# A change to a kernel

A Trainium2 kernel in raw Bass. Each change is traced through the code before it is run; then its result is given, and at the end why.

## The inputs

From the reference program:

~~~python
kernel_name = 'mk_recurrent_d1_jaxref_r4_b70172'
_drawn_inputs = setup_inputs
def setup_inputs(seed: int=0):
    np.random.seed(seed)
    _w = jnp.asarray
    def _L0_attn_setup():
        import jax, jax.numpy as jnp
        import numpy as np
        NUM_HEADS = 16
        key = jax.random.key(seed)
        ks = jax.random.split(key, 11)
        B, S, D = (4, 256, 256)
        M = 128
        hd = D // NUM_HEADS
        s = 0.02
        return {'x': jax.random.normal(ks[0], (B, S, D), jnp.float32), 'Wq': jax.random.normal(ks[1], (D, D), jnp.float32) * s, 'bq': jax.random.normal(ks[2], (D,), jnp.float32) * s, 'Wk': jax.random.normal(ks[3], (D, D), jnp.float32) * s, 'bk': jax.random.normal(ks[4], (D,), jnp.float32) * s, 'Wv': jax.random.normal(ks[5], (D, D), jnp.float32) * s, 'bv': jax.random.normal(ks[6], (D,), jnp.float32) * s, 'Wo': jax.random.normal(ks[7], (D, D), jnp.float32) * s, 'bo': jax.random.normal(ks[8], (D,), jnp.float32) * s, 'rel_k': jax.random.normal(ks[9], (2 * M + 1, hd), jnp.float32), 'rel_v': jax.random.normal(ks[10], (2 * M + 1, hd), jnp.float32)}
    _L0_attn_in = _L0_attn_setup()
    def _L0_ffn_setup():
        import jax, jax.numpy as jnp
        import numpy as np
        D = 256
        H = 1024
        E = 8
        B, N = (2, 512)
        key = jax.random.key(seed)
        ks = jax.random.split(key, 5)
        x = jax.random.normal(ks[0], (B, N, D), dtype=jnp.float32)
        W1 = jax.random.normal(ks[1], (E, D, H), dtype=jnp.float32) / np.sqrt(D)
        W2 = jax.random.normal(ks[2], (E, H, D), dtype=jnp.float32) / np.sqrt(H)
        Wg = jax.random.normal(ks[3], (D, E), dtype=jnp.float32) / np.sqrt(D)
        bg = jax.random.normal(ks[4], (E,), dtype=jnp.float32) * 0.01
        return {'x': x, 'W1': W1, 'W2': W2, 'Wg': Wg, 'bg': bg}
    _L0_ffn_in = _L0_ffn_setup()
    _d = {'L0_attn_x': _L0_attn_in['x'], 'L0_attn_Wq': _L0_attn_in['Wq'], 'L0_attn_bq': _L0_attn_in['bq'], 'L0_attn_Wk': _L0_attn_in['Wk'], 'L0_attn_bk': _L0_attn_in['bk'], 'L0_attn_Wv': _L0_attn_in['Wv'], 'L0_attn_bv': _L0_attn_in['bv'], 'L0_attn_Wo': _L0_attn_in['Wo'], 'L0_attn_bo': _L0_attn_in['bo'], 'L0_attn_rel_k': _L0_attn_in['rel_k'], 'L0_attn_rel_v': _L0_attn_in['rel_v'], 'L0_ffn_W1': _L0_ffn_in['W1'], 'L0_ffn_W2': _L0_ffn_in['W2'], 'L0_ffn_Wg': _L0_ffn_in['Wg'], 'L0_ffn_bg': _L0_ffn_in['bg']}
    _x0 = _d['L0_attn_x']
    _d['L0_attn_x'] = jax.random.normal(jax.random.fold_in(jax.random.key(seed), 1), (2, 2048, 256), dtype=_x0.dtype)
    del _x0
    return _d
def setup_inputs(seed=0):
    import zlib
    import numpy as np
    out = dict(_drawn_inputs(seed))
    spreads = {}
    factors = {'L0_attn_Wq': 4.998,
     'L0_attn_bq': 8.0,
     'L0_attn_Wk': 8.0,
     'L0_attn_bk': 64.0,
     'L0_attn_Wv': 8.0,
     'L0_attn_bv': 25.07,
     'L0_attn_bo': 7.984,
     'L0_attn_rel_k': 4.4,
     'L0_ffn_bg': 7.518}
    for name, (base, spread) in spreads.items():
        noise = np.random.default_rng([zlib.crc32(name.encode()), seed]).standard_normal(out[name].shape)
        drawn = base * np.exp(spread * noise) if base else spread * noise
        out[name] = jnp.asarray(drawn.astype(out[name].dtype))
    for name, factor in factors.items():
        out[name] = (out[name] * factor).astype(out[name].dtype)
    return out
~~~

## The kernel

This version passes the check below. Parts that the changes do not touch are left out, as marked.

~~~python
from contextlib import ExitStack
import concourse.bass as bass
from concourse import mybir
F32 = mybir.dt.float32
BF16 = mybir.dt.bfloat16
I32 = mybir.dt.int32
ALU = mybir.AluOpType
ACT = mybir.ActivationFunctionType
AX_X = mybir.AxisListType.X
P = 128
B, S, D = 2, 2048, 256
HEADS, HD = 16, 16
NBH = HEADS * B
NB = S // P
TILES = B * S // P
DC = D // P
M = 128
NE, FF = 8, 1024
FC = FF // P
XT = TILES + NE - 1
# ... lines 21 to 26 stand in the diff
SHIFTS = 6
ALLROWS = ROWS + SHIFTS
BAND = 3 * P
RELS = 2 * M + 1
WIN = 4 * P
NEARW = 2 * M
CH = 4
CW = S // CH
# ... lines 35 to 42 stand in the diff
    out = []
    for b in blocks:
# ... lines 45 to 49 left out
def wait(eng, sem, value):
    if not (isinstance(value, int) and value <= 0):
        eng.wait_ge(sem, value)
def chain(eng, sem):
    count = [0]
# ... lines 55 to 59 left out
def project(nc, io, dram, con, lg_all):
    CT = 4
# ... lines 62 to 68 left out
    with ExitStack() as ctx:
        def sb(name, shape, dt):
            return ctx.enter_context(nc.sbuf_tensor(name, shape, dt))
        def sem(name):
            return ctx.enter_context(nc.semaphore(name))
# ... lines 74 to 85 left out
        xn = [sb(f"xn{h}", [P, CT, D], F32) for h in range(2)]
# ... lines 87 to 103 left out
        ident_set = sem("ident_set")
# ... lines 105 to 124 left out
        xn_v = dram["xn"].rearrange("(t p) d -> p t d", p=P)
# ... lines 126 to 318 left out
                            mm = nc.tensor.transpose(tp[k % 2][:, d * P:(d + 1) * P], xn[half][:, k, d * P:(d + 1) * P], con["ident"][:, :])
# ... lines 320 to 354 left out
        def sb(name, shape, dt):
            return ctx.enter_context(nc.sbuf_tensor(name, shape, dt))
        def sem(name):
            return ctx.enter_context(nc.semaphore(name))
# ... lines 359 to 362 left out
        before = sb("before", [P, P], BF16)
# ... lines 364 to 370 left out
        base = sb("base", [P, TILES, NE], F32)
# ... lines 372 to 374 left out
        first = sb("first", [P, NE], F32)
# ... lines 376 to 448 left out
def attend(nc, io, dram, con, pos_i, attn):
    with ExitStack() as ctx:
        def sb(name, shape, dt):
            return ctx.enter_context(nc.sbuf_tensor(name, shape, dt))
        def sem(name):
            return ctx.enter_context(nc.semaphore(name))
        def two(name, shape, dt):
            return [sb(f"{name}{i}", shape, dt) for i in range(2)]
        q_front = two("q_front", [ROWS, S], BF16)
        k_front = two("k_front", [ROWS, S], BF16)
        q_back = two("q_back", [ALLROWS, S], BF16)
        k_left = two("k_left", [ALLROWS, S], BF16)
        k_right = two("k_right", [ALLROWS, S], BF16)
# ... lines 462 to 489 stand in the diff
        prel = ctx.enter_context(nc.psum_tensor("prel", [P, 512], F32))
        pband = ctx.enter_context(nc.psum_tensor("pband", [P, 512], F32))
        psmall = ctx.enter_context(nc.psum_tensor("psmall", [P, 512], F32))
        pnear = psmall[:, 0:NEARW]
        prow = psmall[0:SHIFTS, NEARW:512].bitcast(BF16)
        const_in = sem("const_in")
        const_set = sem("const_set")
# ... lines 497 to 500 left out
        v_in = sem("v_in")
        v_built = sem("v_built")
        s1_mm = sem("s1_mm")
        s1_used = sem("s1_used")
        r_mm = sem("r_mm")
        r_evac = sem("r_evac")
        ends_done = sem("ends_done")
        sides_done = sem("sides_done")
        rel_out = [sem(f"rel_out{r}") for r in range(4)]
# ... lines 510 to 521 stand in the diff
        exp_done = sem("exp_done")
        pv_done = sem("pv_done")
        bandT_mm = sem("bandT_mm")
        bandT_evac = sem("bandT_evac")
# ... lines 526 to 533 stand in the diff
        norm_done = sem("norm_done")
        row_in = [sem(f"row_in{i}") for i in range(2)]
        sorted_out = [sem(f"sorted_out{i}") for i in range(2)]
        class Step:
            def __init__(self, hb, off):
                self.dn, self.s = divmod(off, NB)
                self.hb = hb
                self.par = self.dn % 2
                self.head = hb + self.dn // 2
                self.n = hb * 2 + self.dn
                self.r, self.g = divmod(self.s, CH)
                self.valid = not isinstance(hb, int) or 0 <= self.n < NBH
            def count(self, per, more):
                return self.sum(2 * per, self.dn * per + more)
            def count2(self, per, more):
                return self.sum(per, self.dn // 2 * per + more)
            def sum(self, per, more):
                return self.hb * per + more if more else (self.hb - 1) * per + per
        def at_start(hb):
            return isinstance(hb, int) and hb == 0
        def at_end(hb):
            return isinstance(hb, int) and hb == HEADS - 1
        def loop(eng, step):
            for off in range(-NB, 2 * NB):
                step(0, off)
            with eng.Fori(1, HEADS - 1) as hb:
                for off in range(2 * NB):
# ... lines 561 to 573 stand in the diff
                def step(hb, off):
                    if at_start(hb) and off == 1 - NB:
                        sp.dma_start(rv_ends[:, 0, :], io["rel_v"][0, :].partition_broadcast(P)).then_inc(const_in, 16)
                        sp.dma_start(rv_ends[:, 1, :], io["rel_v"][2 * M, :].partition_broadcast(P)).then_inc(const_in, 16)
                        sp.wait_ge(const_set, 1)
                        sp.dma_start(rv_win[:, 0, 0:HD], io["rel_v"][0, :].partition_broadcast(P)).then_inc(const_in, 16)
# ... lines 580 to 586 stand in the diff
                            wait(sp, s1_mm, x.count(64, -64))
                            sp.dma_start(q_front[x.par][:, :], pair_rows(q_tab, x)).then_inc(qf_in[x.par], 16)
                            sp.dma_start(k_front[x.par][:, :], pair_rows(k_tab, x)).then_inc(kf_in[x.par], 16)
                    if off % NB == 2:
                        x = Step(hb, off)
                        if x.valid:
                            wait(sp, st_mm, x.count(64, -64))
# ... lines 594 to 609 stand in the diff
                    x = Step(hb, off + LAG_R - 7)
# ... lines 611 to 617 stand in the diff
                        if r == 0:
                            sp.dma_start(band[x.par][:, 0, P:BAND], sheared(dram["rel"], x.par, 0, 1, WIN, WIN - 1, 2 * P, BAND - P)[:, 0, :]).then_inc(rel_in[x.par][r], 16)
                        if r == 3:
                            sp.dma_start(band[x.par][:, NB - 1, 0:BAND - P], sheared(dram["rel"], x.par, NB - 1, 1, WIN, WIN - 1, P, BAND - P)[:, 0, :]).then_inc(rel_in[x.par][r], 16)
                    z = Step(hb, off - 13)
# ... lines 623 to 626 left out
                    x = Step(hb, off + LAG_R - 3)
                    r = x.r
                    if x.valid:
                        sp.wait_ge(sides_done, x.count(4, r + 1))
# ... lines 631 to 636 stand in the diff
                    return bass.AP(tensor=t.tensor, offset=t.offset + (par * NB + s) * P * width + first,
                                   ap=[[step_p, P], [P * width, count], [1, length]])
                loop(sp, step)
            @block.gpsimd
# ... lines 641 to 663 stand in the diff
                    return nc.gpsimd.tensor_tensor(dst, src, zero[:, :, :], ALU.add)
# ... lines 665 to 678 stand in the diff
                        k = y.count(20, 5 * y.r)
# ... lines 680 to 688 stand in the diff
                        pool.wait_ge(shift_link, k + 1)
                        copied(t[:, :, :, 0], sh[:, :, :]).then_inc(shift_link, 1)
                        pool.wait_ge(shift_link, k + 2)
                        nc.gpsimd.tensor_tensor(sh[:, :, :], sh[:, :, :], t[:, :, :, 0], ALU.subtract).then_inc(shift_link, 1)
                        pool.wait_ge(shift_link, k + 3)
                        copied(t[:, :, :, 1], sh[:, :, :]).then_inc(shift_link, 1)
                        pool.wait_ge(shift_link, k + 4)
# ... lines 696 to 701 stand in the diff
                        ends = rel[x.r % 2][:, :, M:M + RELS:RELS - 1]
                        copied(rel_ends[x.par][:, 4 * x.r:4 * x.r + 4, 0:2], ends).then_inc(ends_done, 1)
# ... lines 704 to 721 stand in the diff
            @block.tensor
            def _(pe):
                def step(hb, off):
                    a = Step(hb, off)
                    t = Step(hb, off - LAG_T)
                    x = Step(hb, off + LAG_R)
# ... lines 728 to 734 stand in the diff
                        if w.valid:
                            wait(pe, winT_evac, w.count(16, w.s + 1))
                        for g in range(CH):
                            mm = nc.tensor.transpose(prow[0:SHIFTS, g * P:(g + 1) * P], shb[y.r % 2][:, g, :], con["ident_bf"][:, :])
                        mm.then_inc(rows_tp, 1)
                    def turn_back():
# ... lines 741 to 787 stand in the diff
                    for u in range(CH):
                        if a.valid:
                            if a.s == 0 and u == 0:
# ... lines 791 to 826 stand in the diff
                        wait(pe, winT_evac, t.count(16, t.s))
                        if off % CH == 1 and y.valid:
                            pe.wait_ge(rows_copied, y.count(4, y.r + 1))
# ... lines 830 to 846 stand in the diff
                for p in range(2):
                    nc.vector.memset(k_left[p][ROWS:ALLROWS, :], 0.0).then_inc(shift_set, 1)
                    nc.vector.memset(k_right[p][ROWS:ALLROWS, :], 1.0).then_inc(shift_set, 1)
                dve.wait_ge(shift_set, 4)
# ... lines 851 to 867 stand in the diff
                        nc.vector.tensor_tensor(lm[:, :, :], lm[:, :, :], rel_ends[last.par][:, four, :], ALU.add).then_inc(max_link, 1)
# ... lines 869 to 893 stand in the diff
                                    ins = nc.vector.tensor_tensor_reduce(dst, src, dst, 1.0, LOWEST, ALU.add, ALU.max, peak)
# ... lines 895 to 902 stand in the diff
                    if o.s == NB - 1 and o.valid:
                        back = prel[:, :].rearrange("p (r g d) -> p r g d", r=CH, g=CH)
                        rv = rden[:, :].rearrange("p (r g) -> p r g", r=CH)
                        dve.wait_ge(back_mm, o.count(1, 1))
# ... lines 907 to 909 left out
                        nc.vector.tensor_tensor(dst, back[:, :, :, 0:HD], rv.unsqueeze(3).to_broadcast([P, CH, CH, HD]), ALU.mult).then_inc(norm_done, 1)
                loop(dve, step)
# ... lines 912 to 932 stand in the diff
                            before = Step(hb, off + LAG_R - 8)
                            wait(act, rel_out[before.r], before.count(16, 16) if before.valid else 0)
                            wait(act, ends_done, x.count(4, x.r - 1))
# ... lines 936 to 966 stand in the diff
        def sb(name, shape, dt):
            return ctx.enter_context(nc.sbuf_tensor(name, shape, dt))
        def sem(name):
            return ctx.enter_context(nc.semaphore(name))
        def two(name, shape, dt):
            return [sb(f"{name}{i}", shape, dt) for i in range(2)]
# ... lines 973 to 983 left out
        px = ctx.enter_context(nc.psum_tensor("px", [P, 512], F32))
        ph = [ctx.enter_context(nc.psum_tensor(f"ph{i}", [P, 512], F32)) for i in range(2)]
        pt = [ctx.enter_context(nc.psum_tensor(f"pt{i}", [P, 512], F32)) for i in range(2)]
        py = ctx.enter_context(nc.psum_tensor("py", [P, 512], F32))
# ... lines 988 to 1011 left out
        with nc.Block() as block:
            @block.sync
            def _(sp):
# ... lines 1015 to 1046 left out
                        mm = nc.tensor.transpose(pa[h][:, d * P:(d + 1) * P], at[h][:, d * P:(d + 1) * P], con["ident"][:, :])
# ... lines 1048 to 1069 left out
                        mm = nc.tensor.transpose(px[:, d * P:(d + 1) * P], xs[h][:, d * P:(d + 1) * P], con["ident"][:, :])
# ... lines 1071 to 1084 left out
                        mm = nc.tensor.transpose(pt[half][:, k * P:(k + 1) * P], hid[h][:, j * P:(j + 1) * P], con["ident"][:, :])
# ... lines 1086 to 1195 left out
    GROUP = 4
    GROUPS = TILES // GROUP
    with ExitStack() as ctx:
        def sb(name, shape, dt):
            return ctx.enter_context(nc.sbuf_tensor(name, shape, dt))
        def sem(name):
            return ctx.enter_context(nc.semaphore(name))
# ... lines 1203 to 1249 left out
        return nc.dram_tensor(name, shape, dt, kind="Internal").ap()
    dram = dict(
        q_stack=scratch("q_stack", [HEADS, ROWS, B * S], BF16),
        k_stack=scratch("k_stack", [HEADS, ROWS, B * S], BF16),
        v=scratch("v_pairs", [NBH, P, NB, HD], F32),
        rel=scratch("rel_scores", [2, NB, P, WIN], F32),
        band_p=scratch("band_probs", [2, NB, P, BAND], F32),
        xn=scratch("x_norm", [TILES * P, D], F32),
# ... lines 1258 to 1261 left out
        def sb(name, shape, dt):
            return ctx.enter_context(nc.sbuf_tensor(name, shape, dt))
        con = dict(ident=sb("ident", [P, P], F32), ident_bf=sb("ident_bf", [P, P], BF16), rel_k=sb("rel_k", [ROWS, RELS], BF16))
# ... lines 1265 to 1298 left out
~~~

## The check

Each version is built for the chip and then run in the instruction-level simulator with its race detector on. The run must end, and the outputs must be finite and agree with the reference within bounds. A version can fail by a data race, a semaphore race, a deadlock, NaN or inf, wrong values, a read of memory that it has not written, or a refusal by the build. The simulator fills memory that was never written with NaN and refuses most reads of bytes that still belong to an earlier tile.

## Change 1, to the kernel above

~~~diff
--- before.py
+++ after.py
@@ -21,6 +21,7 @@
 EPS = 1e-5
 SCALE = HD ** -0.5
 LOWEST = -3.0e38
+NO_KEY = -1.0e9
 QTERM = (0, 0, 0, 1, 1, 2)
 KTERM = (0, 1, 2, 0, 1, 0)
 ROWS = len(QTERM) * HD
@@ -35,8 +36,6 @@
 LAG_R = 14
 LAG_T = 18
 LAG_O = LAG_T + 5
-def order(s):
-    return s // CH + CH * (s % CH)
 def band_blocks(i):
     return [j for j in (i - 1, i, i + 1) if 0 <= j < NB]
 def runs(blocks):
@@ -462,28 +461,27 @@
         rel = two("rel", [P, CH, WIN], F32)
         band = two("band", [P, NB, BAND], F32)
         pwin = two("pwin", [P, CH, NEARW], F32)
-        band_T = two("band_T", [P, CH, BAND], F32)
-        pwin_T = two("pwin_T", [P, CH, NEARW], F32)
-        clip_T = sb("clip_T", [P, CH, 2, P], F32)
-        clip_mask = sb("clip_mask", [P, 2, P], F32)
-        far_T = two("far_T", [P, CH, CW], F32)
-        v_raw = sb("v_raw", [P, NB, HD], F32)
+        pwin_T = sb("pwin_T", [P, 2, S], F32)
+        clip_T = sb("clip_T", [P, 2 * (NB - 1), P], F32)
+        clip_mask = sb("clip_mask", [P, 2, P], BF16)
+        probs_T = two("probs_T", [P, S], F32)
         v_far = [two(f"v_far{k}", [P, NB, 32], F32) for k in range(2)]
         v_near = two("v_near", [P, NB, 32], F32)
         rv_ends = sb("rv_ends", [P, 2, HD], F32)
         rv_win = sb("rv_win", [P, CH, 32], F32)
-        part = two("part", [P, NB, 3, CH], F32)
+        part = sb("part", [P, NB, 3, CH], F32)
         lm = sb("lm", [P, CH, 3], F32)
         rmax = two("rmax", [P, NB], F32)
-        negm = two("negm", [P, NB], F32)
         rel_ends = two("rel_ends", [P, NB, 3], F32)
         sh = sb("sh", [P, CH, 2], F32)
         shb = two("shb", [P, CH, SHIFTS], BF16)
-        outT = sb("outT", [P, CW], F32)
         rden = sb("rden", [P, NB], F32)
         zero = sb("zero", [P, CH, 2], F32)
-        neg_scale = sb("neg_scale", [P, 1], F32)
-        row = two("row", [P, D], F32)
+        outT = pwin_T[:, 0, S - CW:S]
+        v_raw = pwin_T[:, 1, S - CW:S - CW + NB * HD].rearrange("p (i d) -> p i d", d=HD)
+        GROUP = CH * WIN // D
+        rows = [rel[p][:, :, :].rearrange("p g w -> p (g w)").rearrange("p (t d) -> p t d", d=D) for p in range(2)]
+        FIRST_ROW = 23
         ps1 = [ctx.enter_context(nc.psum_tensor(f"ps1_{i}", [P, 512], F32)) for i in range(2)]
         pst = [ctx.enter_context(nc.psum_tensor(f"pst{i}", [P, 512], F32)) for i in range(2)]
         pout = ctx.enter_context(nc.psum_tensor("pout", [P, 512], F32))
@@ -510,12 +508,11 @@
         rel_in = [[sem(f"rel_in{p}{r}") for r in range(4)] for p in range(2)]
         max_link = sem("max_link")
         rmax_ready = sem("rmax_ready")
-        negm_ready = sem("negm_ready")
         shift_link = sem("shift_link")
         shift_ready = sem("shift_ready")
         rows_tp = sem("rows_tp")
         rows_copied = sem("rows_copied")
-        band_exp = sem("band_exp")
+        band_ready = sem("band_ready")
         prob_out = [sem(f"prob_out{r}") for r in range(4)]
         win_in = [sem(f"win_in{i}") for i in range(2)]
         st_mm = sem("st_mm")
@@ -526,8 +523,8 @@
         winT_mm = sem("winT_mm")
         winT_evac = sem("winT_evac")
         clip_ready = sem("clip_ready")
-        clip_used = sem("clip_used")
-        band_pv = sem("band_pv")
+        near_pv = sem("near_pv")
+        all_pv = sem("all_pv")
         out_evac = sem("out_evac")
         back_mm = sem("back_mm")
         den_ready = sem("den_ready")
@@ -561,13 +558,17 @@
                     step(hb, off)
             for off in range(2 * NB + LAG_O):
                 step(HEADS - 1, off)
-        def far_pieces(j, g):
+        def pieces(j, g, kinds):
             blocks = range(CH * g, CH * g + CH)
-            out = []
-            for right, sel in ((1, [i for i in blocks if i <= j - 2]), (0, [i for i in blocks if i >= j + 2])):
-                if sel:
-                    out.append((right, (sel[0] - CH * g) * P, (sel[-1] + 1 - CH * g) * P))
-            return out
+            sel = dict(left=[i for i in blocks if i >= j + 2], right=[i for i in blocks if i <= j - 2],
+                       near=[i for i in blocks if abs(i - j) <= 1])
+            return [(kind, (sel[kind][0] - CH * g) * P, (sel[kind][-1] + 1 - CH * g) * P) for kind in kinds if sel[kind]]
+        FAR = ("right", "left")
+        ALL = ("near", "right", "left")
+        def near_columns(j):
+            bl = band_blocks(j)
+            return bl[0] * P, (bl[-1] + 1) * P
+        CONSTS = 18
         with nc.Block() as block:
             @block.sync
             def _(sp):
@@ -580,7 +581,7 @@
                         sp.dma_start(rv_win[:, 1, 0:HD], io["rel_v"][0:M, :]).then_inc(const_in, 16)
                         sp.dma_start(rv_win[:, 2, 0:HD], io["rel_v"][M:2 * M, :]).then_inc(const_in, 16)
                         sp.dma_start(rv_win[:, 3, 0:HD], io["rel_v"][2 * M, :].partition_broadcast(P)).then_inc(const_in, 16)
-                        sp.wait_ge(const_set, 22)
+                        sp.wait_ge(const_set, CONSTS + 2)
                     if off % NB == 0:
                         x = Step(hb, off + NB)
                         if x.valid:
@@ -594,16 +595,25 @@
                             sp.dma_start(q_back[x.par][0:ROWS, :], pair_rows(q_tab, x)).then_inc(back_in[x.par], 16)
                             sp.dma_start(k_left[x.par][0:ROWS, :], pair_rows(k_tab, x)).then_inc(back_in[x.par], 16)
                             sp.dma_start(k_right[x.par][0:ROWS, :], pair_rows(k_tab, x)).then_inc(back_in[x.par], 16)
+                    if off % NB == 4:
+                        x = Step(hb, off)
+                        if x.valid:
+                            wait(sp, near_pv, x.count(2, -2))
                             wait(sp, v_built, x.count(1, 0))
-                            sp.dma_start(v_raw[:, :, :], v_tab[x.n]).then_inc(v_in, 16)
-                    if at_end(hb) and off < TILES:
-                        wait(sp, sorted_out[off % 2], 16 * (off // 2))
-                        sp.dma_start(row[off % 2][:, :], dram["xn"][off * P:(off + 1) * P, :]).then_inc(row_in[off % 2], 16)
+                            sp.dma_start(v_raw, v_tab[x.n]).then_inc(v_in, 16)
+                    tok = off - FIRST_ROW + 1
+                    if at_end(hb) and 0 <= tok < TILES and tok % GROUP == 0:
+                        k = tok // GROUP
+                        if k < 2:
+                            sp.wait_ge(rel_out[2 + k], NBH * 16)
+                        else:
+                            sp.wait_ge(sorted_out[k % 2], 16 * GROUP * (k // 2))
+                        sp.dma_start(rows[k % 2], xn_v[:, tok:tok + GROUP, :]).then_inc(row_in[k % 2], 16)
                     if off % CH != 1:
                         return
                     y = Step(hb, off - 9)
                     if y.valid:
-                        sp.wait_ge(band_exp, y.count(16, 4 * y.r + 4))
+                        sp.wait_ge(band_ready, y.count(16, 4 * y.r + 4))
                         wait(sp, win_in[y.r % 2], y.count(32, 16 * (y.r // 2 + 1) - 32))
                         sp.dma_start(dram["band_p"][y.par, 4 * y.r:4 * y.r + 4].rearrange("s p w -> p s w"),
                                      band[y.par][:, 4 * y.r:4 * y.r + 4, :]).then_inc(prob_out[y.r], 16)
@@ -611,7 +621,7 @@
                     r = x.r
                     if x.valid:
                         sp.wait_ge(rel_out[r], x.count(16, 16))
-                        wait(sp, bandT_mm, x.count(16, 4 * r + 4 - 32))
+                        wait(sp, bandT_mm, x.count(16, min(4 * r + 5, NB) - 32))
                         wait(sp, prob_out[r], x.count(16, -16))
                         s0, s1 = 4 * r + (r == 0), 4 * r + 4 - (r == 3)
                         sp.dma_start(band[x.par][:, s0:s1, :], sheared(dram["rel"], x.par, s0, s1 - s0, WIN, WIN - 1, P, BAND)).then_inc(rel_in[x.par][r], 16)
@@ -631,6 +641,7 @@
                         wait(sp, rel_in[x.par][r], x.count2(32 if r in (0, 3) else 16, 0))
                         sp.dma_start(dram["rel"][x.par, 4 * r:4 * r + 4].rearrange("s p w -> p s w"), rel[r % 2][:, :, :]).then_inc(rel_out[r], 16)
                 q_tab, k_tab, v_tab = dram["q_stack"], dram["k_stack"], dram["v"]
+                xn_v = dram["xn"].rearrange("(t p) d -> p t d", p=P)
                 def pair_rows(t, x):
                     return t[x.head, :, x.par * S:(x.par + 1) * S]
                 def sheared(t, par, s, count, width, step_p, first, length):
@@ -641,23 +652,22 @@
             def _(pool):
                 pool.memset(rv_win[:, :, :], 0.0).then_inc(const_set, 1)
                 pool.memset(zero[:, :, :], 0.0).then_inc(const_set, 1)
+                pool.memset(part[:, :, :, :], LOWEST).then_inc(const_set, 1)
                 for p in range(2):
                     pool.memset(rel_ends[p][:, :, :], 0.0).then_inc(const_set, 1)
                     pool.memset(rel[p][:, :, 0:1], 0.0).then_inc(const_set, 1)
-                    pool.memset(part[p][:, :, :, :], LOWEST).then_inc(const_set, 1)
-                    pool.memset(band[p][:, 0, 0:P], 0.0).then_inc(const_set, 1)
-                    pool.memset(band[p][:, NB - 1, BAND - P:BAND], 0.0).then_inc(const_set, 1)
+                    pool.memset(band[p][:, 0, 0:P], NO_KEY).then_inc(const_set, 1)
+                    pool.memset(band[p][:, NB - 1, BAND - P:BAND], NO_KEY).then_inc(const_set, 1)
                     for v in (v_far[0][p], v_far[1][p], v_near[p]):
                         pool.memset(v[:, :, HD:HD + 1], 1.0)
                         pool.memset(v[:, :, HD + 1:32], 0.0).then_inc(const_set, 1)
                 pool.memset(clip_mask[:, :, :], 1.0).then_inc(const_set, 1)
-                pool.memset(neg_scale[:, :], -SCALE).then_inc(const_set, 1)
-                pool.wait_ge(const_set, 20)
-                pool.affine_select(out=clip_mask[:, 0, :], in_=clip_mask[:, 0, :], compare_op=ALU.is_gt, fill=0.0, base=0,
+                pool.wait_ge(const_set, CONSTS)
+                pool.affine_select(out=clip_mask[:, 1, :], in_=clip_mask[:, 1, :], compare_op=ALU.is_gt, fill=0.0, base=0,
                                    pattern=[[1, P]], channel_multiplier=-1).then_inc(const_set, 1)
-                pool.affine_select(out=clip_mask[:, 1, :], in_=clip_mask[:, 1, :], compare_op=ALU.is_ge, fill=0.0, base=0,
+                pool.affine_select(out=clip_mask[:, 0, :], in_=clip_mask[:, 0, :], compare_op=ALU.is_ge, fill=0.0, base=0,
                                    pattern=[[-1, P]], channel_multiplier=1).then_inc(const_set, 1)
-                pool.wait_ge(const_set, 22)
+                pool.wait_ge(const_set, CONSTS + 2)
                 pool.wait_ge(const_in, 16 * 6)
                 zero_sides = zero[:, :, :].unsqueeze(3).to_broadcast([P, CH, 2, M - 1])
                 def copied(dst, src):
@@ -665,14 +675,14 @@
                 def step(hb, off):
                     w = Step(hb, off - LAG_T - 1)
                     if w.valid:
-                        bi = order(w.s)
-                        k0, k1 = int(bi == 0), 2 - int(bi == NB - 1)
-                        pool.wait_ge(bandT_evac, w.count(16, w.s + 1))
-                        if w.g == 0:
-                            wait(pool, clip_used, w.count(4, w.r))
-                        nc.gpsimd.tensor_tensor(clip_T[:, w.g, k0:k1, :],
-                                                band_T[w.r % 2][:, w.g, :].rearrange("p (b c) -> p b c", b=3)[:, 2 * k0:2 * k1 - 1:2, :],
-                                                clip_mask[:, k0:k1, :], ALU.mult).then_inc(clip_ready, 1)
+                        j = w.s
+                        k0, k1 = int(j == 0), 2 - int(j == NB - 1)
+                        pool.wait_ge(bandT_evac, w.count(16, j + 1))
+                        if j == 0:
+                            wait(pool, all_pv, w.count(1, 0))
+                        to = clip_T[:, j - 1 + NB * k0:j + NB * (k1 - 1):NB, :]
+                        of = probs_T[j % 2][:, :].rearrange("p (i c) -> p i c", c=P)[:, j - 1 + 2 * k0:j + 2 * (k1 - 1):2, :]
+                        nc.gpsimd.tensor_tensor(to, of, clip_mask[:, k0:k1, :], ALU.mult).then_inc(clip_ready, 1)
                     y = Step(hb, off - 4)
                     if off % CH == 0 and y.valid:
                         g = y.count(4, y.r)
@@ -680,9 +690,6 @@
                         four = slice(4 * y.r, 4 * y.r + 4)
                         t = shb[y.r % 2][:, :, :].rearrange("p g (k t) -> p g k t", k=2)
                         pool.wait_ge(rmax_ready, g + 1)
-                        wait(pool, band_exp, y.count(16, 4 * y.r + 4 - 32))
-                        nc.gpsimd.tensor_tensor(negm[y.par][:, four], rmax[y.par][:, four], neg_scale[:, 0:1].to_broadcast([P, CH]),
-                                                ALU.mult).then_inc(negm_ready, 1)
                         wait(pool, rows_tp, y.count(4, y.r - 1))
                         nc.gpsimd.tensor_tensor(sh[:, :, :], rel_ends[y.par][:, four, 0:2],
                                                 rmax[y.par][:, four].unsqueeze(2).to_broadcast([P, CH, 2]), ALU.subtract).then_inc(shift_link, 1)
@@ -696,6 +703,10 @@
                         nc.gpsimd.tensor_tensor(sh[:, :, :], sh[:, :, :], t[:, :, :, 1], ALU.subtract).then_inc(shift_link, 1)
                         pool.wait_ge(shift_link, k + 5)
                         copied(t[:, :, :, 2], sh[:, :, :]).then_inc(shift_ready, 1)
+                        for i in range(4 * y.r, 4 * y.r + 4):
+                            bl = band_blocks(i)
+                            s = band[y.par][:, i, (bl[0] - i + 1) * P:(bl[-1] - i + 2) * P]
+                            nc.gpsimd.tensor_scalar(s, s, rmax[y.par][:, i:i + 1], None, ALU.subtract).then_inc(band_ready, 1)
                     x = Step(hb, off + LAG_R - 3)
                     if off % CH == 1 and x.valid:
                         pool.wait_ge(r_evac, x.count(16, 4 * x.r + 4))
@@ -704,18 +715,19 @@
                         sides = rel[x.r % 2][:, :, :].rearrange("p g (b w) -> p g b w", w=M)[:, :, 0:4:3, 1:M]
                         nc.gpsimd.tensor_tensor(sides, ends.unsqueeze(3).to_broadcast([P, CH, 2, M - 1]), zero_sides, ALU.add).then_inc(sides_done, 1)
                     z = Step(hb, off)
-                    if off % NB == 7 and z.valid:
+                    if off % NB == 9 and z.valid:
                         pool.wait_ge(v_in, z.count(16, 16))
-                        wait(pool, band_pv, z.count(4, -4))
+                        wait(pool, all_pv, z.count(1, -1))
                         for k in range(2):
-                            nc.gpsimd.tensor_tensor(v_far[k][z.par][:, :, 0:HD], v_raw[:, :, :],
+                            nc.gpsimd.tensor_tensor(v_far[k][z.par][:, :, 0:HD], v_raw,
                                                     rv_ends[:, k, :].unsqueeze(1).to_broadcast([P, NB, HD]), ALU.add)
-                        nc.gpsimd.tensor_copy(v_near[z.par][:, :, 0:HD], v_raw[:, :, :]).then_inc(v_built, 1)
-                    tok = off - 1
+                        nc.gpsimd.tensor_copy(v_near[z.par][:, :, 0:HD], v_raw).then_inc(v_built, 1)
+                    tok = off - FIRST_ROW
                     if at_end(hb) and 0 <= tok < TILES:
-                        pool.wait_ge(row_in[tok % 2], 16 * (tok // 2 + 1))
+                        k, slot = divmod(tok, GROUP)
+                        pool.wait_ge(row_in[k % 2], 16 * (k // 2 + 1))
                         pool.indirect_dma_start(out=dram["xs"][:, :], out_offset=bass.IndirectOffsetOnAxis(ap=pos_i[:, tok:tok + 1], axis=0),
-                                                in_=row[tok % 2][:, :], in_offset=None).then_inc(sorted_out[tok % 2], 16)
+                                                in_=rows[k % 2][:, slot, :], in_offset=None).then_inc(sorted_out[k % 2], 16)
                 loop(pool, step)
                 for h in range(2):
                     pool.wait_ge(sorted_out[h], 16 * TILES // 2)
@@ -728,7 +740,7 @@
                     w = Step(hb, off - LAG_T - 1)
                     y = Step(hb, off - 5)
                     o = Step(hb, off - LAG_O)
-                    i = order(a.s)
+                    ended = Step(hb, off - LAG_T - 2)
                     def shift_rows():
                         pe.wait_ge(shift_ready, y.count(4, y.r + 1))
                         wait(pe, rows_copied, y.count(4, y.r))
@@ -741,47 +753,40 @@
                         pe.wait_ge(out_evac, o.count(1, 1))
                         wait(pe, r_evac, x.count(16, x.s + 1) if x.valid else NBH * 16)
                         for r in range(CH):
-                            mm = nc.tensor.transpose(prel[:, r * P:(r + 1) * P], outT[:, r * P:(r + 1) * P], con["ident"][:, :])
+                            mm = nc.tensor.transpose(prel[:, r * P:(r + 1) * P], pwin_T[:, 0, S - CW + r * P:S - CW + (r + 1) * P], con["ident"][:, :])
                         mm.then_inc(back_mm, 1)
-                    def weighted(r, g, values, probs, last=False):
-                        return nc.tensor.matmul(pout[32 * g:32 * g + 32, r * P:(r + 1) * P], values, probs, start=False, stop=last,
-                                                skip_group_check=True)
-                    def clipped_values(r):
-                        pe.wait_ge(clip_ready, w.count(16, 4 * r + 4))
-                        for k in range(2):
-                            for g in range(CH):
-                                if 0 <= CH * g + r + 2 * k - 1 < NB:
-                                    mm = weighted(r, g, rv_win[:, 3 * k, :], clip_T[:, g, k, :])
-                        mm.then_inc(clip_used, 1)
-                    def band_values(r, parts):
-                        for b in parts:
-                            for g in range(CH):
-                                j = CH * g + r + b - 1
-                                if 0 <= j < NB:
-                                    weighted(r, g, v_near[w.par][:, j, :], band_T[r % 2][:, g, b * P:(b + 1) * P])
-                    def near_values(r):
-                        pe.wait_ge(winT_evac, w.count(16, 4 * r + 4))
-                        for b in range(2):
-                            for g in range(CH):
-                                mm = weighted(r, g, rv_win[:, 1 + b, :], pwin_T[r % 2][:, g, b * P:(b + 1) * P], last=(r == CH - 1 and b == 1))
-                        mm.then_inc(band_pv, 1)
-                    def far_values():
+                    def weighted(g, c0, c1, values, probs, first=False):
+                        return nc.tensor.matmul(pout[32 * g:32 * g + 32, c0:c1], values, probs, start=first, stop=False, skip_group_check=True)
+                    def clipped_values(kind, n):
+                        for g in range(CH):
+                            i0, i1 = max(CH * g, kind), min(CH * g + CH, NB - 1 + kind)
+                            first = (NB - 2) * kind
+                            mm = weighted(g, (i0 - CH * g) * P, (i1 - CH * g) * P, rv_win[:, 3 - 3 * kind, :],
+                                          clip_T[:, first + i0:first + i1, :].rearrange("p i c -> p (i c)"))
+                        return mm
+                    def near_values(b):
+                        for g in range(CH):
+                            mm = weighted(g, 0, CW, rv_win[:, 1 + b, :], pwin_T[:, b, g * CW:(g + 1) * CW])
+                        return mm
+                    def key_values():
                         if w.s == 0:
                             pe.wait_ge(v_built, w.count(1, 1))
                             wait(pe, out_evac, w.count(1, 0))
                         pe.wait_ge(exp_done, w.count(64, 4 * w.s + 4))
-                        for nth in range(2):
+                        pe.wait_ge(bandT_evac, w.count(16, w.s + 1))
+                        values = dict(near=v_near[w.par], right=v_far[1][w.par], left=v_far[0][w.par])
+                        for nth in range(3):
                             for g in range(CH):
-                                pieces = far_pieces(w.s, g)
-                                if nth < len(pieces):
-                                    right, c0, c1 = pieces[nth]
-                                    mm = nc.tensor.matmul(pout[32 * g:32 * g + 32, c0:c1], v_far[right][w.par][:, w.s, :], far_T[w.s % 2][:, g, c0:c1],
-                                                          start=(w.s == 0 and nth == 0), stop=False, skip_group_check=True)
+                                ps = pieces(w.s, g, ALL)
+                                if nth < len(ps):
+                                    kind, c0, c1 = ps[nth]
+                                    mm = weighted(g, c0, c1, values[kind][:, w.s, :], probs_T[w.s % 2][:, g * CW + c0:g * CW + c1],
+                                                  first=(w.s == 0 and nth == 0))
                         mm.then_inc(pv_done, 1)
                     if t.valid and t.s == 0:
                         if at_start(hb) and t.n == 0:
                             pe.wait_ge(shift_set, 8)
-                            pe.wait_ge(const_set, 22)
+                            pe.wait_ge(const_set, CONSTS + 2)
                             pe.wait_ge(const_in, 16 * 6)
                         pe.wait_ge(back_in[t.par], t.count2(48, 48))
                         pe.wait_ge(rows_copied, t.count(4, 4))
@@ -791,36 +796,41 @@
                                 pe.wait_ge(qf_in[a.par], a.count2(16, 16))
                                 pe.wait_ge(kf_in[a.par], a.count2(16, 16))
                             wait(pe, s1_used, a.count(64, 4 * a.s + u - 1))
-                            nc.tensor.matmul(ps1[u % 2][:, :], q_front[a.par][:, i * P:(i + 1) * P], k_front[a.par][:, u * CW:(u + 1) * CW],
+                            nc.tensor.matmul(ps1[u % 2][:, :], q_front[a.par][:, a.s * P:(a.s + 1) * P], k_front[a.par][:, u * CW:(u + 1) * CW],
                                              start=True, stop=True).then_inc(s1_mm, 1)
                         if t.valid:
                             wait(pe, exp_done, t.count(64, 4 * t.s + u - 1))
-                            for right, c0, c1 in far_pieces(t.s, u):
-                                k = (k_right if right else k_left)[t.par]
+                            for kind, c0, c1 in pieces(t.s, u, FAR):
+                                k = dict(right=k_right, left=k_left)[kind][t.par]
                                 mm = nc.tensor.matmul(pst[u % 2][:, c0:c1], k[:, t.s * P:(t.s + 1) * P], q_back[t.par][:, u * CW + c0:u * CW + c1],
                                                       start=True, stop=True)
                             mm.then_inc(st_mm, 1)
-                        if u == 1 and w.valid:
-                            far_values()
+                        if u == 0 and ended.s == NB - 1 and ended.valid:
+                            pe.wait_ge(clip_ready, ended.count(16, 16))
+                            clipped_values(0, ended.n).then_inc(all_pv, 1)
                         if u == 1 and x.valid:
                             if x.s == 0:
                                 pe.wait_ge(qf_in[x.par], x.count2(16, 16))
                             wait(pe, r_evac, x.count(16, x.s))
                             if t.s == LAG_O - LAG_T:
                                 wait(pe, norm_done, t.count(1, 0))
-                            xi = order(x.s)
-                            nc.tensor.matmul(prel[:, 0:RELS], q_front[x.par][:, xi * P:(xi + 1) * P], con["rel_k"][:, :], start=True, stop=True).then_inc(r_mm, 1)
+                            nc.tensor.matmul(prel[:, 0:RELS], q_front[x.par][:, x.s * P:(x.s + 1) * P], con["rel_k"][:, :], start=True, stop=True).then_inc(r_mm, 1)
                         if u == 1 and off % CH == 1 and y.valid:
                             shift_rows()
+                        if u == (2 if w.s == 0 else 1) and w.valid:
+                            key_values()
+                        if u >= 2 and w.s == NB - 1 and w.valid:
+                            pe.wait_ge(winT_evac, w.count(16, 16))
+                            near_values(u - 2).then_inc(near_pv, 1)
                         if u == 2 and o.s == NB - 1 and o.valid:
                             turn_back()
                     if t.valid:
-                        bi = order(t.s)
-                        pe.wait_ge(band_exp, t.count(16, t.s + 1))
+                        bl = band_blocks(t.s)
+                        pe.wait_ge(band_ready, t.count(16, bl[-1] + 1))
                         wait(pe, bandT_evac, t.count(16, t.s))
-                        for j in band_blocks(bi):
-                            b = j - bi + 1
-                            mm = nc.tensor.transpose(pband[:, b * P:(b + 1) * P], band[t.par][:, t.s, b * P:(b + 1) * P], con["ident"][:, :])
+                        for i in bl:
+                            b = t.s - i + 1
+                            mm = nc.tensor.transpose(pband[:, (i - t.s + 1) * P:(i - t.s + 2) * P], band[t.par][:, i, b * P:(b + 1) * P], con["ident"][:, :])
                         mm.then_inc(bandT_mm, 1)
                         if t.g == 0:
                             pe.wait_ge(win_in[t.r % 2], t.count(32, 16 * (t.r // 2 + 1)))
@@ -830,17 +840,9 @@
                         for b in range(2):
                             mm = nc.tensor.transpose(pnear[:, b * P:(b + 1) * P], pwin[t.r % 2][:, t.g, b * P:(b + 1) * P], con["ident"][:, :])
                         mm.then_inc(winT_mm, 1)
-                    if w.valid:
-                        if w.g == CH - 1:
-                            clipped_values(w.r)
-                            if w.r == CH - 1:
-                                band_values(w.r, (0, 1, 2))
-                                near_values(w.r)
-                        elif w.r > 0:
-                            if w.g < 2:
-                                band_values(w.r - 1, ((0, 1), (2,))[w.g])
-                            else:
-                                near_values(w.r - 1)
+                    if w.s == NB - 1 and w.valid:
+                        pe.wait_ge(clip_ready, w.count(16, 15))
+                        clipped_values(1, w.n)
                 loop(pe, step)
             @block.vector
             def _(dve):
@@ -851,17 +853,16 @@
                 for p in range(2):
                     nc.vector.memset(k_left[p][ROWS:ROWS + 3, :], 1.0).then_inc(shift_set, 1)
                     nc.vector.memset(k_right[p][ROWS:ROWS + 3, :], 0.0).then_inc(shift_set, 1)
-                dve.wait_ge(const_set, 22)
+                dve.wait_ge(const_set, CONSTS + 2)
                 def step(hb, off):
                     a = Step(hb, off)
-                    i = order(a.s)
-                    w = Step(hb, off - LAG_T - 1)
+                    i = a.s
                     last = Step(hb, off - 1)
                     four = slice(4 * last.r, 4 * last.r + 4)
                     links = last.count(8, 2 * last.r)
                     def piece_maxima():
                         dve.wait_ge(s1_used, last.count(64, 16 * last.r + 16))
-                        nc.vector.tensor_reduce(lm[:, :, :], part[last.par][:, four, :, :], AX_X, ALU.max).then_inc(max_link, 1)
+                        nc.vector.tensor_reduce(lm[:, :, :], part[:, four, :, :], AX_X, ALU.max).then_inc(max_link, 1)
                     def add_relative():
                         dve.wait_ge(max_link, links + 1)
                         dve.wait_ge(ends_done, last.count(4, last.r + 1))
@@ -869,25 +870,20 @@
                     def row_maxima():
                         dve.wait_ge(max_link, links + 2)
                         wait(dve, shift_ready, last.count(4, last.r + 1 - 8))
+                        wait(dve, band_ready, last.count(16, 4 * last.r + 4 - 32))
                         nc.vector.tensor_reduce(rmax[last.par][:, four], lm[:, :, :], AX_X, ALU.max).then_inc(rmax_ready, 1)
                     maxima = (piece_maxima, add_relative, row_maxima)
-                    def near():
-                        dve.wait_ge(winT_mm, w.count(16, w.s + 1))
-                        if w.g == 0:
-                            wait(dve, band_pv, w.count(4, w.r - 1))
-                        nc.vector.tensor_copy(pwin_T[w.r % 2][:, w.g, :], pnear[:, :]).then_inc(winT_evac, 1)
                     for u in range(CH):
                         if a.valid and a.g == 0 and u == 0:
                             dve.wait_ge(rel_in[a.par][a.r], a.count2(32 if a.r in (0, 3) else 16, 32 if a.r in (0, 3) else 16))
                         if a.valid:
                             dve.wait_ge(s1_mm, a.count(64, 4 * a.s + u + 1))
                             blocks = range(CH * u, CH * u + CH)
-                            pieces = [(0, [j for j in blocks if j <= i - 2]), (1, [j for j in blocks if j >= i + 2]),
-                                      (2, [j for j in blocks if abs(j - i) <= 1])]
-                            pieces = [(kind, sel) for kind, sel in pieces if sel]
-                            for kind, sel in pieces:
+                            parts = [(0, [j for j in blocks if j <= i - 2]), (1, [j for j in blocks if j >= i + 2]),
+                                     (2, [j for j in blocks if abs(j - i) <= 1])]
+                            for kind, sel in [(kind, sel) for kind, sel in parts if sel]:
                                 src = ps1[u % 2][:, (sel[0] - CH * u) * P:(sel[-1] + 1 - CH * u) * P]
-                                peak = part[a.par][:, a.s, kind, u:u + 1]
+                                peak = part[:, a.s, kind, u:u + 1]
                                 if kind == 2:
                                     b = sel[0] - i + 1
                                     dst = band[a.par][:, a.s, b * P:(b + len(sel)) * P]
@@ -895,8 +891,6 @@
                                 else:
                                     ins = nc.vector.tensor_reduce(peak, src, AX_X, ALU.max)
                             ins.then_inc(s1_used, 1)
-                        if u == 0 and w.valid:
-                            near()
                         if last.valid and last.g == CH - 1 and u < 3:
                             maxima[u]()
                     o = Step(hb, off - LAG_O)
@@ -912,21 +906,29 @@
             @block.scalar
             def _(act):
                 def step(hb, off):
-                    e = Step(hb, off - LAG_T - 1 - NB)
+                    ended = Step(hb, off - LAG_T - 2)
                     x = Step(hb, off + LAG_R)
                     t = Step(hb, off - LAG_T)
                     y = Step(hb, off - 5)
                     w = Step(hb, off - LAG_T - 1)
                     def finished():
-                        act.wait_ge(band_pv, e.count(4, 4))
-                        nc.scalar.activation(outT[:, :], pout[:, :], ACT.Copy).then_inc(out_evac, 1)
-                    def turned():
-                        bl = band_blocks(order(w.s))
-                        c0, c1 = (bl[0] - order(w.s) + 1) * P, (bl[-1] - order(w.s) + 2) * P
+                        act.wait_ge(all_pv, ended.count(1, 1))
+                        nc.scalar.activation(outT, pout[:, :], ACT.Copy).then_inc(out_evac, 1)
+                    def near_keys():
+                        c0, c1 = near_columns(w.s)
+                        b0 = (w.s - 1) * P
                         act.wait_ge(bandT_mm, w.count(16, w.s + 1))
-                        if w.g == 0:
-                            wait(act, band_pv, w.count(4, w.r - 1))
-                        nc.scalar.activation(band_T[w.r % 2][:, w.g, c0:c1], pband[:, c0:c1], ACT.Copy).then_inc(bandT_evac, 1)
+                        nc.scalar.activation(probs_T[w.s % 2][:, c0:c1], pband[:, c0 - b0:c1 - b0], ACT.Exp, scale=SCALE).then_inc(bandT_evac, 1)
+                    def window():
+                        act.wait_ge(winT_mm, w.count(16, w.s + 1))
+                        if w.s == 0:
+                            wait(act, near_pv, w.count(2, 0))
+                        if w.s == NB - CH:
+                            wait(act, back_mm, w.count(1, 0))
+                            if Step(hb, off - LAG_T - 1 + NB).valid:
+                                act.wait_ge(v_built, w.count(1, 2))
+                        nc.scalar.activation(pwin_T[:, :, w.s * P:(w.s + 1) * P], pnear.rearrange("p (b c) -> p b c", b=2),
+                                             ACT.Exp, scale=SCALE).then_inc(winT_evac, 1)
                     def relative():
                         act.wait_ge(r_mm, x.count(16, x.s + 1))
                         if x.g == 0:
@@ -936,31 +938,25 @@
                         nc.scalar.activation(rel[x.r % 2][:, x.g, M:M + RELS], prel[:, 0:RELS], ACT.Copy).then_inc(r_evac, 1)
                     def shift_rows():
                         act.wait_ge(rows_tp, y.count(4, y.r + 1))
-                        rows = q_back[y.par][ROWS:ALLROWS, :].rearrange("k (g r c) -> k g r c", g=CH, r=CH)[:, :, y.r, :]
-                        nc.scalar.activation(rows, prow.rearrange("k (g c) -> k g c", g=CH), ACT.Copy).then_inc(rows_copied, 1)
-                    if e.s == 0 and e.valid:
-                        finished()
+                        nc.scalar.activation(q_back[y.par][ROWS:ALLROWS, y.r * CW:(y.r + 1) * CW], prow, ACT.Copy).then_inc(rows_copied, 1)
+                    if w.valid:
+                        near_keys()
+                        window()
                     if t.valid:
                         wait(act, pv_done, t.count(16, t.s - 1))
+                        wait(act, clip_ready, t.count(16, t.s - 1))
                     for u in range(CH):
                         if t.valid:
                             act.wait_ge(st_mm, t.count(64, 4 * t.s + u + 1))
-                            for _, c0, c1 in far_pieces(t.s, u):
-                                ins = nc.scalar.activation(far_T[t.s % 2][:, u, c0:c1], pst[u % 2][:, c0:c1], ACT.Exp, scale=SCALE)
+                            for _, c0, c1 in pieces(t.s, u, FAR):
+                                ins = nc.scalar.activation(probs_T[t.s % 2][:, u * CW + c0:u * CW + c1], pst[u % 2][:, c0:c1], ACT.Exp, scale=SCALE)
                             ins.then_inc(exp_done, 1)
-                        if u == 1 and w.valid:
-                            turned()
+                        if u == 0 and ended.s == NB - 1 and ended.valid:
+                            finished()
                         if u == 1 and x.valid:
                             relative()
                         if u == 1 and off % CH == 1 and y.valid:
                             shift_rows()
-                    if y.valid:
-                        bl = band_blocks(order(y.s))
-                        c0, c1 = (bl[0] - order(y.s) + 1) * P, (bl[-1] - order(y.s) + 2) * P
-                        if y.g == 0:
-                            act.wait_ge(negm_ready, y.count(4, y.r + 1))
-                        nc.scalar.activation(band[y.par][:, y.s, c0:c1], band[y.par][:, y.s, c0:c1], ACT.Exp,
-                                             bias=negm[y.par][:, y.s:y.s + 1], scale=SCALE).then_inc(band_exp, 1)
                 loop(act, step)
 def experts(nc, io, dram, con, attn, expert_i):
     with ExitStack() as ctx:
~~~

### Trace

1. The diff, hunk by hunk.
   - Constants and helpers: adds `NO_KEY`; drops `order`, so slots are natural query tiles.
   - Buffers: `pwin_T` [P,2,S], `clip_T` [P,30,P], `clip_mask` in BF16, `probs_T` x2, a single `part`. `outT` and `v_raw` become views of `pwin_T`, `rows` a view of `rel`.
   - Semaphores: `band_exp` becomes `band_ready`; `near_pv` and `all_pv` replace `clip_used` and `band_pv`; `negm_ready` goes.
   - `pieces`, `near_columns`, `CONSTS = 18`.
   - SP: v load at off%16==4, grouped row loads, new `bandT_mm` bound.
   - Pool: new memsets, masks, clip, in-place subtraction on `band`, v build at 9, scatters from off 23.
   - PE: transposes by key block; `pout` accumulated per key.
   - DVE: natural order; the window copy is gone.
   - ACT: Exp while evacuating `pband` and `pnear`; `finished` one step after the last block.

2. Constants. Three single memsets, 7 per parity (rel_ends, rel, two band, three v) = 14, and `clip_mask` give 18. The two selects give 20 = `CONSTS + 2`. All waits agree.

3. Space. Removed: 12288+8192+4096+1024+16384+1024+768+128+2048+4+2048 = 48004 bytes per partition. Added: 16384+15360+512+16384 = 48640. Growth is 636 bytes. The printed `attend` buffers come to about 178000, under about 208 KiB (the Trainium skill's SBUF page), with the persistent tensors still to be added.

4. Clip indices. j=0: `to` is 15:16, `of` is block 1, mask 1. j=7: `to` is 6 and 22, `of` is blocks 6 and 8. j=14: 13 and 29. j=15: `to` 14, `of` block 14, mask 0. Thus slot i holds key i+1 (i 0..14) and slot 14+i holds key i-1 (i 1..15). `clipped_values(0)` takes 0..14 with `rv_win[3]`; kind 1 takes 14+i0.. with `rv_win[0]`. For key i-1 the distance is p-c-128, below -128 when c>p, which is the `is_gt` mask, now at index 1. Correct.

5. Band values. Pool waits `rmax_ready`, which follows the DVE wait `s1_used` 16r+16, so the DVE writes of the four rows are complete. It subtracts rmax in place; Exp with SCALE then equals the old bias form. Edge blocks keep -1e9, are never subtracted, and reach `pwin` through DRAM; Exp turns them into 0. Is rmax overwritten too soon? `wait(dve, band_ready, ...4 * last.r + 4 - 32)` closes that.

6. Band reload. Row i is now transposed for keys i-1..i+1, so rows 4r..4r+3 are last read at key 4r+4, count 4r+5, capped at 16: exactly the new bound, two pairs back. Pair n-2's key 4r+4 runs at off 16n-10+4r and the reload at 16n-7+4r. `prob_out` is waited too. PE's `bl[-1] + 1` covers the latest row it reads.

7. `pband` and `probs_T`. PE puts query i at (i-j+1)*P; ACT reads c0-(j-1)*P: the same. Can ACT overwrite `probs_T[j%2]` while PE or Pool reads block j-2? In the preceding step ACT waited `pv_done` and `clip_ready` at count j-1, covering block j-2, before both far and near writes. At j=0 count -1 covers the previous pair's block 14, the same buffer. PE waits `exp_done` and `bandT_evac`; Pool waits `bandT_evac`.

8. `pout` accumulation. At j=0, g=0: near 0:256 with start, then left 256:512 without. The PSUM page states that the first clears bits for the bank and quadrant, so the second overwrites. g=1..3 start with one 512-wide left piece. Each quadrant gets one start. j=1, u=0 has near 0,1,2 and left 3, so every FAR group has a piece and `mm` is fresh. Totals add far, near, window and both clips once.

9. End of pair n. At w.s==15 (off 16n+34): key values, near values at u=2 and 3 (`near_pv` +2) after `winT_evac` 16, then kind 1 after `clip_ready` 15, enough for keys 0..14. At 16n+35, u=0: waits 16, kind 0, `all_pv`. ACT `finished` follows in its u=0; PE `key_values` for the next pair is delayed to u=2 and waits `out_evac`. Pool at next j=0 waits `all_pv` before touching `clip_T`. PE's u=0 needs only the previous step of Pool, DVE and ACT, so no cycle. The Tensor page gives in-order matmul completion, so one increment covers the earlier ones.

10. `outT` lies in `pwin_T[:,0,1536:2048]`. It is written after `all_pv`, hence after near reads. `turn_back` for n runs at 16n+38; the window of n+1 reaches column 1536 at 16n+47 and waits `back_mm` w.count(1,0). Closed.

11. `v_raw` lies in `pwin_T[:,1,1536:1792]`. The load for n at 16n+4 waits `near_pv` 2n-2, which means pair n-2's near reads (16n+2) are done, and `v_built` n. Pair n-1's window writes there at 16n+15 after `v_built` w.count(1,2) = n+1, made at 16n+9. The guard `.valid` skips pair 31. Pair 0 waits for 2, supplied at off 25. The v targets of parity n wait `all_pv` n-1, pair n-2, issued at 16n+3. No wait points to a later step.

12. `rows` on `rel`. GROUP is 2048/256 = 8. SP loads tok 0 at off 22 after `rel_out[2]` = 512, and tok 8 at off 30 after `rel_out[3]` = 512: the last users of `rel[0]` and `rel[1]`. Does the Pool copy out of `rel` end first? `rel_out` DMAs wait `sides_done`, the later Pool instruction; each core handles its share in order, so completion of the later implies the earlier. tok 16 and 24 wait 128, all eight scatters of groups 0 and 1. Pool runs off 23..54; the loop ends at 54. Final counts are 2*8*16 = 256, matching `16 * TILES // 2`.

13. Single `part`. Rows 12..15 are read by DVE at a.s==0 of the next pair, which writes row 0; row 12 comes twelve steps later, behind `max_link` waits. The LOWEST slots depend only on the row, so they stay valid.

14. `psmall`. PE `shift_rows` waits `winT_evac` w.s+1 before writing `prow`; window transposes wait `rows_copied`. `prow` is 256 words as 512 bf16, matching CW, and `q_back` columns r*512+g*128 are query tile 4r+g. ACT reads `pnear` as [P,2,128] to a like shape. The output layout 32g, r*P remains tile 4g+r, as the transpose back expects. Pool operands are all SBUF, so no PSUM rule is met.

15. Hidden lines: the `pwin` load (623-626) and the denominator (907-909) are left out; their printed surroundings keep the same meaning of counts. The riskiest new access is the v DMA into `pwin_T`, closed by `wait(sp, near_pv, x.count(2, -2))` together with ACT's `act.wait_ge(v_built, w.count(1, 2))`. No fault was met; the forecast is that the version passes, with residual risk in the long aliasing schedule.

Verdict before the run: it passes the check (chance of passing: 86 in 100).

### Result

The version failed with a data race.

~~~text
PsumBankConflict: PSUM bank conflict (core 0): PE WRITE(prel) and the earlier DVE READ(prel) both use PSUM bank 5, partitions 0-31, and nothing orders them: the earlier instruction is DVE instruction #4173 and engine PE is only synchronized with DVE instructions through #4171.
Prior Instruction I-12463 : DVE TensorTensor wait:S[den_ready]>=31 out=[dt.float32@attn_set+7680:[[8192, 128], [16, 4], [64, 4], [1, 16]]] in=[dt.float32@prel_set:[[512, 128], [32, 16], [1, 16]], dt.float32@rden_set:[[16, 128], [1, 16], [0, 16]]] op=AluOpType.mult  update:S[norm_done]++1
Current Instruction I-10513 :  PE Matmult wait:S[r_evac]>=512 out=[dt.float32@prel_set:[[512, 128], [1, 128]]] in=[dt.float32@ident_set:[[128, 128], [1, 128]], dt.float32@pwin_T_set+1536:[[4096, 128], [1, 128]]] start_tensor_calc=True stop_tensor_calc=True is_transpose=True tile_size=(128, 128) tile_position=(0, 0) 
~~~

## Trying a fix

The message has PE writing `prel` (bank 5) in `turn_back` while DVE's normalizing multiply may still read it. `den_ready>=31` marks pair 30's multiply; `r_evac>=512` marks a turn with `x` invalid, here pair 31's at last-head off 54. PE is synchronized with DVE only through #4171, the multiply is #4173. The wait on `norm_done` sits under `x.valid`: at off 39 `t` is pair 31 at s=5, but `x` is pair 32, so it is skipped. `s1_used` waits end at off 15. Formerly `winT_evac` came from DVE's `near()` and ordered the tail; the change moved it to ACT's `window()`. Pair 31's turn needs `norm_done` 31. Hoisting the existing wait out of `x.valid` supplies it and serves both kinds of `prel` writer.

~~~diff
--- before.py
+++ after.py
@@ -809,10 +809,10 @@
                             pe.wait_ge(clip_ready, ended.count(16, 16))
                             clipped_values(0, ended.n).then_inc(all_pv, 1)
+                        if u == 1 and t.valid and t.s == LAG_O - LAG_T:
+                            wait(pe, norm_done, t.count(1, 0))
                         if u == 1 and x.valid:
                             if x.s == 0:
                                 pe.wait_ge(qf_in[x.par], x.count2(16, 16))
                             wait(pe, r_evac, x.count(16, x.s))
-                            if t.s == LAG_O - LAG_T:
-                                wait(pe, norm_done, t.count(1, 0))
                             nc.tensor.matmul(prel[:, 0:RELS], q_front[x.par][:, x.s * P:(x.s + 1) * P], con["rel_k"][:, :], start=True, stop=True).then_inc(r_mm, 1)
                         if u == 1 and off % CH == 1 and y.valid:
~~~

At last-head offs 7, 23 and 39 PE waits for 29, 30 and 31 multiplies; each was issued one step earlier by DVE and needs only a PE turn already made, so no cycle arises. Count 31 orders pair 30's read before pair 31's turn. Steady-state waits keep their values, and no space changes. The failing instruction lies in the last turn, so most of the schedule had run; a hidden late race or a value error remains possible. Chance of passing: 88 in 100.

The patched version passed the check.

The run confirms that the hoisted wait orders the last turn; the patched version was not run on a chip. Two slips: "`x` is pair 32" should read pair 33, and "`s1_used` waits end at off 15" should read off 31. The patch cures the fault. Its wait at off 23 adds nothing that `s1_used` lacks, and at off 39 PE waits fifteen steps before it must. The head of `turn_back` is the other place to mend.

## Why change 1 failed

The rule is in the Trainium skill's PSUM page: accesses of two engines to one bank and quadrant must be ordered. Before the change, DVE's window copies 4 to 15 of pair 31 followed pair 30's division, and PE waited for all 16 before the turn. A chip has no such order either. A late DVE would collide or read overwritten data, though `turn_back` comes 16 steps later (not run).

The trace in hindsight. The miss begins in step 1, which records for DVE that "the window copy is gone" and is never followed by a list of what that copy's increment ordered. Step 10 studies `turn_back` only for its source, `pwin_T`. Its destination `prel` gets no check against the DVE division of the previous pair. Step 14 uses `winT_evac` for `psmall` alone, without asking which other accesses the old DVE increment ordered.

The printed code was enough. Counted over all heads, pair 30's division falls at step 518 and pair 31's `turn_back` at 534. The last `s1_used` increment is at step 511 and the last `rmax_ready` at 512, so no later DVE signal reaches PE before that turn. Pair 29's division, at step 502, is still covered by the `s1_used` waits, so only the last pair's turn is exposed. The patched version adds the missing link at step 519.

Step 15's "No fault was met" is therefore false. The sums in step 3 and the counts in steps 2, 10, 11 and 12 recount correctly.

To carry over. When a semaphore's increment moves from one engine to another, list every earlier instruction of the old engine that its waiters were ordered after. Redo this for the last iterations, where waits under a `valid` guard drop out.
